# A change to a kernel

A Trainium2 kernel in Tile. Each change is traced through the code before it is run; then its result is given, and at the end why.

## The inputs

From the reference program:

~~~python
kernel_name = 'mk_gnn_preln_d1_gnn_r8_0cdbfd'
_drawn_inputs = setup_inputs
def setup_inputs(seed: int=0):
    np.random.seed(seed)
    _w = jnp.asarray
    def _rec_inputs():
        import jax
        import jax.numpy as jnp
        _gk = jax.random.key(seed)
        x = -0.0008691 + 1 * jax.random.normal(jax.random.fold_in(_gk, 1), (6250, 128), jnp.float32)
        _s = jax.random.randint(jax.random.fold_in(_gk, 2), (100000,), 0, 6250, jnp.int32)
        _d = jax.random.randint(jax.random.fold_in(_gk, 3), (100000,), 0, 6250, jnp.int32)
        _loop = jnp.arange(6250, dtype=jnp.int32)
        src = jnp.concatenate([_s, _d, _loop])
        dst = jnp.concatenate([_d, _s, _loop])
        _o = jnp.argsort(dst, stable=True)
        src = src[_o]
        dst = dst[_o]
        return (x, src, dst)
    x, src, dst = _rec_inputs()
    def _L0_gnn_setup():
        import jax, jax.numpy as jnp
        import numpy as np
        N_NODES = 1250
        N_EDGES = 80000
        IN_CH = 128
        OUT_CH = 128
        key = jax.random.key(seed)
        k1, k2, k3, k4 = jax.random.split(key, 4)
        x = jax.random.normal(k1, (N_NODES, IN_CH), dtype=jnp.float32)
        edge_index = jax.random.randint(k2, (2, N_EDGES), 0, N_NODES, dtype=jnp.int64)
        bound = 1.0 / np.sqrt(2 * IN_CH)
        W = jax.random.uniform(k3, (OUT_CH, 2 * IN_CH), dtype=jnp.float32, minval=-bound, maxval=bound)
        b = jax.random.uniform(k4, (OUT_CH,), dtype=jnp.float32, minval=-bound, maxval=bound)
        return {'x': x, 'W': W, 'b': b, 'edge_index': edge_index}
    _L0_gnn_all = _L0_gnn_setup()
    _L0_gnn_in = {k: v for k, v in _L0_gnn_all.items() if k in ('W', 'b')}
    del _L0_gnn_all
    return {'x': x, 'src': src, 'dst': dst, 'L0_gnn_W': _L0_gnn_in['W'], 'L0_gnn_b': _L0_gnn_in['b']}
def setup_inputs(seed=0):
    import zlib
    import numpy as np
    out = dict(_drawn_inputs(seed))
    spreads = {}
    factors = {}
    for name, (base, spread) in spreads.items():
        noise = np.random.default_rng([zlib.crc32(name.encode()), seed]).standard_normal(out[name].shape)
        drawn = base * np.exp(spread * noise) if base else spread * noise
        out[name] = jnp.asarray(drawn.astype(out[name].dtype))
    for name, factor in factors.items():
        out[name] = (out[name] * factor).astype(out[name].dtype)
    return out
~~~

## The kernel

This version passes the check below. Parts that the changes do not touch are left out, as marked.

~~~python
import math
from contextlib import ExitStack
import concourse.bass as bass
import concourse.tile as tile
from concourse import mybir
from concourse.masks import make_identity
F32 = mybir.dt.float32
BF16 = mybir.dt.bfloat16
I32 = mybir.dt.int32
I16 = mybir.dt.int16
F16 = mybir.dt.float16
F32R = mybir.dt.float32r
AF = mybir.ActivationFunctionType
ALU = mybir.AluOpType
PSUM = bass.MemoryType.PSUM
DRAM = bass.MemoryType.DRAM
P = 128
FMAX = float.fromhex("0x1.fffffep+127")
BMAX = float.fromhex("0x1p+125")
BIG = 1.0e38
EPS = 1e-5
MAGIC = 12582912.0
L = 125
LD = 49
WIN = 1792
REST = 512
SH = 43
U = 8
GB = 6
TL = 10
NEAR = 4
def divisor_near(n, target, most):
    return min((d for d in range(1, most + 1) if n % d == 0), key=lambda d: abs(d - target))
def gnn_kernel(tc, x, src, dst, W, b, out):
    nc = tc.nc
    N, C = x.shape
    E = src.shape[0]
    Q = N // L
    assert C == P and Q * L == N and Q <= 50 and P * LD >= N and E >= WIN
    SB = divisor_near(E, max(math.isqrt(E), 1 + E // 400), 2048)
    NB = E // SB
    assert NB <= 512
    W2 = WIN
    NBLK = W2 // P
    assert W2 % P == 0
    NS = REST
    NG = NS // U
    assert NS % U == 0
    lo = [max(0, b * P * N // E - NEAR) for b in range(NBLK)]
    hi = [min(LD - 1, (b + 1) * P * N // E + NEAR) for b in range(NBLK)]
    within_ = [[b for b in range(NBLK) if lo[b] <= d <= hi[b]] for d in range(LD)]
    NBM = max(len(w) for w in within_)
    assert all(w and w == list(range(w[0], w[-1] + 1)) for w in within_)
    assert all(w[0] >= v[0] for v, w in zip(within_, within_[1:]))
    KF = 64 + Q
    LASTD = N - (P - 1) * LD
    SPLIT = ((0, L // 16 * 16), (L // 16 * 16, L))
    V = nc.vector
    G_ = nc.gpsimd
    A_ = nc.scalar
    T_ = nc.tensor
    def at(ap, offset, pattern):
        return bass.AP(tensor=ap.tensor, offset=ap.offset + offset, ap=pattern)
    def gather(o, table, idx):
        G_.indirect_dma_start(out=o, out_offset=None, in_=table,
                              in_offset=bass.IndirectOffsetOnAxis(ap=idx, axis=0))
    with ExitStack() as ctx:
        const = ctx.enter_context(tc.tile_pool(name="const", bufs=1))
        dram = ctx.enter_context(tc.tile_pool(name="dram", bufs=1, space=DRAM))
        Bt = dram.tile([N, C], F32, name="Bt")
        At = dram.tile([N, C], F32, name="At")
        SelD = dram.tile([KF, Q, L + 1], F16, name="SelD")
        M = dram.tile([P * NS + 1, C], F32, name="M")
        M_v = M[:P * NS].rearrange("(p k) c -> p k c", k=NS)
        bad = const.tile([1, 1], I32, name="bad")
        ident = const.tile([P, P], F32, name="ident")
        with ExitStack() as body:
            body.enter_context(tc.manual_schedule())
            keep = body.enter_context(tc.tile_pool(name="keep", bufs=1))
            rows = body.enter_context(tc.tile_pool(name="rows", bufs=GB))
            identb = keep.tile([P, P], BF16, name="identb")
            Bp = keep.tile([L + 1, 2, Q, C], F32R, name="Bp")
            Sel = keep.tile([KF, Q, L + 1], F16, name="Sel")
            TQ = keep.tile([P, NBLK, P], BF16, name="TQ")
            TD = keep.tile([P, NBLK, P], BF16, name="TD")
            TV = keep.tile([P, NBLK, P], BF16, name="TV")
            Vf = [keep.tile([KF, TL * LD], F16, name=f"Vf{i}") for i in range(2)]
            vbias = keep.tile([Q, 3], F32, name="vbias")
            sbias = keep.tile([P, Q], F32, name="sbias")
            dd = keep.tile([P, LD, 1], BF16, name="dd")
            adj = keep.tile([P, 2], F32, name="adj")
            Diff = keep.tile([P, 2, P], F32, name="Diff")
            vs = keep.tile([P, TL // 2 * LD], F32, name="vs")
            ridx = keep.tile([P, REST], I32, name="ridx")
            sdl = keep.tile([P, NS], F32, name="sdl")
            slim = keep.tile([P, NS], F32, name="slim")
            badc = keep.tile([P, 16], F32, name="badc")
            ones = keep.tile([P, P], F32, name="ones")
            nbias = keep.tile([P, LD + 1], F32, name="nbias")
            ends = keep.tile([P, LD + 1], F32, name="ends")
            last_e = keep.tile([P, LD], I32, name="last_e")
            has = keep.tile([P, LD], F32, name="has")
            rowbase = keep.tile([P, 1], F32, name="rowbase")
            R48 = keep.tile([P, LD % U, C], F32, name="R48")
            Gt = [None] * NG
            state = {"gathered": 0, "ran": 0, "prev": None}
            def gather_group():
                i = state["gathered"]
                state["gathered"] = i + 1
                G = rows.tile([P, U, C], F32, name="G")
                Gt[i] = G
                for j in range(U):
                    k = i * U + j
                    gather(G[:, j], Bt[:, :], ridx[:, k:k + 1])
            def stream_step():
                k = state["ran"]
                if k == NS:
                    return
                state["ran"] = k + 1
                i, j = divmod(k, U)
                G = Gt[i]
                if state["prev"] is not None:
                    V.scalar_tensor_tensor(G[:, j], state["prev"], slim[:, k:k + 1], G[:, j],
                                           op0=ALU.min, op1=ALU.max)
                state["prev"] = G[:, j]
                if j == U - 1:
                    nc.sync.dma_start(M_v[:, i * U:i * U + U], G)
            Rt = []
            def extract(d):
                g, j = divmod(d, U)
                if j == 0:
                    Rt.append(rows.tile([P, U, C], F32, name="G") if g < LD // U else R48)
                gather(Rt[g][:, j], M[:, :], last_e[:, d:d + 1])
# ... lines 134 to 137 left out
            def onehots(t):
                if t >= len(tiles):
                    return [], []
                l0, nl = tiles[t]
                h = hots[t % 2]
                if t < 2:
                    oneh[t] = (h.tile([P, Q + 1, NBLK, TL], BF16, name="OHQ"),
                               h.tile([P, (LD - 1) * NBM * TL + NBLK * TL], BF16, name="OHD"))
                else:
                    oneh[t] = oneh[t - 2]
                oq, od = oneh[t]
                ls = slice(l0, l0 + nl)
                def ends_():
                    for a, f in ((0, 1.0), (Q, -1.0)):
                        G_.memset(oq[:, a], f)
                def sgn(a):
                    A_.activation(oq[:, a, :, :nl], TQ[:, :, ls], AF.Sign, scale=2.0, bias=sbias[:, a:a + 1])
                def val_of(d):
                    bs_ = slice(within_[d][0], within_[d][-1] + 1)
                    o = od[:, d * NBM * TL:d * NBM * TL + NBLK * TL].rearrange("p (b l) -> p b l", l=TL)
                    V.scalar_tensor_tensor(o[:, bs_, :nl], TD[:, bs_, ls], float(d + 1), TV[:, bs_, ls],
                                           op0=ALU.is_equal, op1=ALU.mult)
                def val_last():
                    def every(ap):
                        return ap.rearrange("p (o b) -> p o b", o=1).to_broadcast([P, LD, NBLK])
                    od_last = oneh["last"] = accp.tile([P, LD, NBLK], BF16, name="od_last")
                    V.tensor_tensor(od_last, every(TD[:, :, P - 1]), dd.to_broadcast([P, LD, NBLK]), ALU.is_equal)
                    V.tensor_tensor(od_last, od_last, every(TV[:, :, P - 1]), ALU.mult)
                if t < 2:
                    ends_()
                return [lambda a=a: sgn(a) for a in range(1, Q)], \
                       [lambda d=d: val_of(d) for d in range(LD)] + [val_last] * (t == len(tiles) - 1)
# ... lines 170 to 190 left out
                def out_():
                    for r in (0, 64):
                        A_.copy(vs[r:r + Q + 1, :m], st["v"][r:r + Q + 1, :m])
                def diff():
                    for j in range(2):
                        T_.matmul(st["v"][:, j * m:j * m + m], Diff[:, j], vs[:, :m], start=True, stop=True)
                def rows_u():
                    A_.activation(f[:Q, :n], st["v"][:Q, :n], AF.Identity, bias=vbias[:, 0:1])
                def rows_t():
                    A_.activation(st["v"][:Q, :n], st["v"][:Q, :n], AF.Square, bias=vbias[:, 1:2])
                    A_.activation(f[64:64 + Q, :n], st["v"][:Q, :n], AF.Identity, scale=0.5, bias=vbias[:, 2:3])
                return [lambda k=k, b_=b_, o=o: mat(k, b_, o) for k in range(nl // 2) for b_ in range(NBLK)
                        for o in (0, 1)], [out_, diff, rows_u, rows_t]
            with ExitStack() as pre:
                pool = pre.enter_context(tc.tile_pool(name="pre", bufs=1))
                cmp_ = ExitStack()
                work = cmp_.enter_context(tc.tile_pool(name="work", bufs=3, side="right"))
                ps_d = pre.enter_context(tc.tile_pool(name="ps_d", bufs=1, space=PSUM))
                ps_t = pre.enter_context(tc.tile_pool(name="ps_t", bufs=1, space=PSUM))
                ps_m = pre.enter_context(tc.tile_pool(name="ps_m", bufs=3, space=PSUM))
                dup = ps_d.tile([P, W2], F32, name="dup")
                lasts_i = pool.tile([1, NB], I32, name="lasts_i")
# ... lines 213 to 218 left out
                def load_x(g, engines):
                    n = min(U, Q - g * U)
                    if g not in xg:
                        xg[g] = rows.tile([P, U, C], F32, name="G") if n == U else pool.tile([P, n, C], F32, name="xt")
                    for e, (p0, p1) in zip(engines, SPLIT):
                        e.dma_start(xg[g][p0:p1, :n], x_q[p0:p1, g * U:g * U + n])
                load_x(0, (nc.sync, A_))
                w_sb = pool.tile([P, 2 * C], F32, name="w_sb")
                A_.dma_start(w_sb, W)
                load_x(1, (nc.sync, A_))
                b_sb = pool.tile([1, C], F32, name="b_sb")
                A_.dma_start(b_sb, at(b, 0, [[C, 1], [1, C]]))
                load_x(2, (nc.sync, A_))
                thr = pool.tile([P, 1], F32, name="thr")
# ... lines 233 to 235 left out
                eps = pool.tile([L, 1], F32, name="eps")
# ... lines 237 to 239 left out
                negid = pool.tile([P, P], F32R, name="negid")
                V.tensor_scalar_mul(negid, ident, -1.0)
                onesb = pool.tile([3, P], BF16, name="onesb")
                V.memset(onesb, 1.0)
                rr = pool.tile([KF, L + 1], F32, name="rr")
                part = pool.tile([KF, 1], F32, name="part")
                on = pool.tile([KF, 2], F32, name="on")
                r64 = pool.tile([KF, L + 1], F32, name="r64")
                cm = pool.tile([KF, L + 1], F16, name="cm")
                G_.iota(rr, pattern=[[1, L + 1]], base=-63, channel_multiplier=0, allow_small_or_imprecise_dtypes=True)
                dg = pool.tile([Q, 2, L + 1], F16, name="dg")
# ... lines 251 to 254 left out
                none = pool.tile([1, 3, C], F32, name="none")
                for i, v in enumerate((float.fromhex("-0x1.ffep+127"), 0.0, -FMAX / 2)):
                    G_.memset(none[:, i], v)
                lasts_f = pool.tile([1, NB], F32, name="lasts_f")
                V.tensor_copy(lasts_f, lasts_i)
                p = ps_m.tile([P, 512], F32, name="pm")
                T_.matmul(p[:, :NB], ones[:1, :], lasts_f, start=True, stop=True)
                junk = pool.tile([P, WIN], BF16, name="junk")
                below = pool.tile([P, 1], F32, name="below")
                below_i = pool.tile([P, 1], I32, name="below_i")
                within = pool.tile([P, 1], F32, name="within")
                begin = pool.tile([P, 1], F32, name="begin")
                begin_i = pool.tile([P, 1], I32, name="begin_i")
# ... lines 268 to 270 left out
                dwin = pool.tile([P, WIN], I32, name="dwin")
                swin = pool.tile([P, WIN], I32, name="swin")
                blk = swin[:, :SB]
                gather(blk, dst.rearrange("(b s) -> b s", s=SB), below_i[:, 0:1])
                LOb = work.tile([P, W2], BF16, name="LOb", bufs=1)
                HIb = work.tile([P, W2], BF16, name="HIb", bufs=1)
# ... lines 277 to 279 left out
                kk = pool.tile([P, REST], F32, name="kk")
                stats = pool.tile([L, Q, 6], F32, name="stats")
                mv = pool.tile([L, Q, 2], F32, name="mv")
                rstd = pool.tile([L, Q], F32, name="rstd")
                nmr = pool.tile([L, Q], F32, name="nmr")
                def moments(g):
                    for q in range(g * U, min(g * U + U, Q)):
                        V.bn_stats(stats[:, q], xg[g][:L, q % U])
                    for q in range(g * U, min(g * U + U, Q)):
                        V.bn_aggr(mv[:, q], stats[:, q])
                def group(g):
                    return slice(g * U, min(g * U + U, Q))
                def scales_a(g):
                    A_.activation(rstd[:, group(g)], mv[:, group(g), 1], AF.Sqrt, bias=eps)
                def scales_b(g):
                    r = rstd[:, group(g)]
                    V.reciprocal(r, r)
                    V.scalar_tensor_tensor(nmr[:, group(g)], mv[:, group(g), 0], -1.0, r, op0=ALU.mult, op1=ALU.mult)
                w12 = pool.tile([P, C], F32, name="w12")
# ... lines 299 to 309 left out
                bb = pool.tile([1, 3, C], BF16, name="bb")
                bl = pool.tile([1, C], F32, name="bl")
                b3 = pool.tile([3, 2, C], BF16, name="b3")
# ... lines 313 to 318 left out
                qa = pool.tile([P, W2], F32, name="qa")
# ... lines 320 to 330 left out
                xg[3] = rows.tile([P, U, C], F32, name="G")
# ... lines 332 to 336 left out
                pb = ps_m.tile([P, 512], F32, name="pm")
                T_.matmul(pb[:1, :P], begin, ident, start=True, stop=True)
                bs = pool.tile([1, 2 * P - 1], F32, name="bs")
                wT = pool.tile([P, 2 * C], F32, name="wT")
                p = ps_m.tile([P, 512], F32, name="pm")
# ... lines 342 to 350 left out
                for g in (1, 2):
                    scales_b(g)
                G_.memset(Sel.rearrange("p q m -> p (q m)").bitcast(F32), 0.0)
                G_.iota(kk, pattern=[[1, REST]], base=1, channel_multiplier=0, allow_small_or_imprecise_dtypes=True)
                for v in Vf:
                    G_.memset(v, 1.0)
                G_.iota(sbias, pattern=[[-2, Q]], base=1, channel_multiplier=0, allow_small_or_imprecise_dtypes=True)
                G_.memset(Diff, 0.0)
                G_.memset(vs, 0.0)
                for k, f in ((0, 0.5), (1, -0.5), (64, 0.5), (65, -0.5)):
                    o = Diff[:, k // 64, :Q]
                    G_.affine_select(out=o, in_=o, compare_op=ALU.not_equal, fill=f, base=-k, pattern=[[-1, Q]],
                                     channel_multiplier=1)
                G_.iota(dd[:, :, 0], pattern=[[1, LD]], base=1, channel_multiplier=0, allow_small_or_imprecise_dtypes=True)
                G_.memset(adj, 0.0)
                for j, f in enumerate((100.0, -100.0)):
                    G_.affine_select(out=adj[:, j:j + 1], in_=adj[:, j:j + 1], compare_op=ALU.not_equal, fill=f,
                                     base=1 - P, pattern=[[0, 1]], channel_multiplier=1)
                G_.iota(nbias, pattern=[[-2, LD + 1]], base=-1, channel_multiplier=0,
                        allow_small_or_imprecise_dtypes=True)
                G_.iota(rowbase, pattern=[[1, 1]], base=0, channel_multiplier=NS, allow_small_or_imprecise_dtypes=True)
                for i, v in enumerate((62.0, 61.5, -0.125)):
                    G_.memset(vbias[:, i:i + 1], v)
                G_.dma_start(SelD, Sel)
                for i, k in enumerate((0, 64)):
                    G_.dma_start(at(SelD, k * Q * (L + 1), [[(Q + 1) * (L + 1), Q], [1, L + 1]]), dg[:, i])
                for q in range(2):
                    G_.dma_start(SelD[Q + q:Q + q + 1], cm[Q + q:Q + q + 1].rearrange("p (o m) -> p o m", o=1)
                                      .to_broadcast([1, Q, L + 1]))
                G_.dma_start(Sel, SelD)
                dlf = dwin.bitcast(F32)
                dlc = pool.tile([P, WIN], BF16, name="dlc")
                q16 = pool.tile([P, W2], BF16, name="q16")
                KA = work.tile([P, 64 + W2], I16, name="KA", bufs=1)
                KB = work.tile([P, 64 + W2], I16, name="KB", bufs=1)
                first = pool.tile([P, W2], BF16, name="first")
                val = pool.tile([P, W2], BF16, name="val")
                csum = pool.tile([P, W2], F16, name="csum")
                nres = pool.tile([P, 1], F32, name="nres")
                def count(e, s):
                    for c0 in range(0, W2, 512):
                        c1 = min(c0 + 512, W2)
                        T_.matmul(dup[:, c0:c1], identb, e[:, c0:c1], start=s == 1, stop=s == SH + 3)
                def shift(s):
                    e = work.tile([P, W2], BF16, name="eq")
                    i1 = KB[:, 65 - s:65 - s + W2] if s % 2 else KA[:, 64 - s:64 - s + W2]
                    V.tensor_tensor(e, KA[:, 64:], i1, ALU.is_equal)
                    count(e, s)
                def deep():
                    s = SH + 1
                    e = work.tile([P, W2], BF16, name="eq")
                    V.memset(e[:, :s], 0.0)
                    V.tensor_tensor(e[:, s:], dlc[:, s:], dlc[:, :W2 - s], ALU.is_equal)
                    count(e, s)
                def off(j, bound, op, s):
                    e = work.tile([P, W2], BF16, name="eq")
                    V.scalar_tensor_tensor(e, dlc, adj[:, j:j + 1], bound, op0=ALU.add, op1=op)
                    count(e, s)
                def turned(s, t, b0):
                    g = min(4, NBLK - b0)
                    pt = ps_m.tile([P, 4, P], BF16, name="ptb", tag="pm")
                    for j in range(g):
                        T_.transpose(pt[:, j], s[:, (b0 + j) * P:(b0 + j + 1) * P], identb)
                    A_.copy(t[:, b0:b0 + g], pt[:, :g])
                res = junk
                pk = dwin
                sh_ = qa.bitcast(I32)
                def move(i):
                    n = W2 - (1 << i)
                    V.tensor_scalar(sh_[:, :n], pk[:, 1 << i:], 1 << (19 + i), None, op0=ALU.bitwise_and)
                    V.copy_predicated(pk[:, :n], sh_[:, :n], pk[:, 1 << i:])
                def spread():
                    V.tensor_scalar(ridx, pk[:, :REST], 8191, None, op0=ALU.bitwise_and)
                    V.tensor_scalar(nres, csum[:, W2 - 1:W2], -1.0, float(W2), op0=ALU.mult, op1=ALU.add)
                    V.tensor_scalar(sh_[:, :REST], pk[:, :REST], 13, 63, op0=ALU.logical_shift_right,
                                    op1=ALU.bitwise_and)
                    V.tensor_scalar(kk, kk, nres, 63.0, op0=ALU.is_gt, op1=ALU.mult)
                    V.tensor_tensor(sdl, sh_[:, :REST], kk, ALU.max)
                    s = slim[:, 1:NS]
                    V.tensor_tensor(s, sdl[:, 1:NS], sdl[:, :NS - 1], ALU.is_equal)
                    V.tensor_scalar(s, s, -0.5, FMAX, op0=ALU.add, op1=ALU.mult)
                ln = ExitStack()
                lw = ln.enter_context(tc.tile_pool(name="lw", bufs=2))
                st = {}
                pts = ps_t.tile([P, 2, 2, P], F32, name="pt")
                def norm(i, j):
                    q = 2 * i + j
                    if j == 0:
                        st["xn", i] = lw.tile([L, 2, C], F32, name="xn")
                        st["pt", i] = pts[:, i % 2]
                    A_.activation(st["xn", i][:, j], xg[q // U][:L, q % U], AF.Identity, scale=rstd[:, q:q + 1],
                                  bias=nmr[:, q:q + 1])
                def turn(i):
                    for j in range(2):
                        T_.transpose(st["pt", i][:, j, :L], st["xn", i][:, j], ident[:L, :L])
                def relu(i):
                    st["hT", i] = lw.tile([P, 2, P], F32, name="hT")
                    A_.activation(st["hT", i][:, :, :L], st["pt", i][:, :, :L], AF.Relu)
                def weigh(i, j):
                    if j == 0:
                        st["pm", i] = ps_m.tile([P, 2, 2 * C], F32, name="pm")
                    pm = st["pm", i]
                    T_.matmul(pm[:L, j], st["hT", i][:, j, :L], wT, start=j == 0, stop=False, skip_group_check=True)
                    if j == 1:
                        T_.matmul(pm[:L, :, C:], onesb[:, :L], b3, start=False, stop=False, skip_group_check=True)
                def keep_all(i):
                    if i % 2 == 0:
                        st["ba", i // 2] = lw.tile([L, 4, 2 * C], F32, name="ba", bufs=2)
                    A_.copy(st["ba", i // 2][:, i % 2 * 2:i % 2 * 2 + 2], st["pm", i][:L])
                def piece(i, e):
                    A_.copy(Bp[:L, e, 2 * i:2 * i + 2], st["pm", i][:L, :, :C])
                def less(i, e):
                    T_.matmul(st["pm", i][:L, :, :C], negid[:L, :L], Bp[:L, e, 2 * i:2 * i + 2], start=False,
                              stop=True, skip_group_check=True)
                def store(i):
                    if i % 2 or i == NH - 1:
                        q0, q1 = i // 2 * 4, 2 * i + 2
                        for o, c in ((Bt_q, 0), (At_q, C)):
                            for p0, p1 in SPLIT:
                                nc.sync.dma_start(o[p0:p1, q0:q1], st["ba", i // 2][p0:p1, :q1 - q0, c:c + C])
                NH = Q // 2
                made = {"ln": 0}
                def step():
                    i = made["ln"]
                    new, mid_, old = i < NH, 0 <= i - 1 < NH, 0 <= i - 2 < NH
                    made["ln"] = i + 1
                    if mid_:
                        relu(i - 1)
                        weigh(i - 1, 0)
                    if old:
                        piece(i - 2, 0)
                        keep_all(i - 2)
                        less(i - 2, 0)
                    if new:
                        norm(i, 0)
                        norm(i, 1)
                    if mid_:
                        weigh(i - 1, 1)
                    if old:
                        piece(i - 2, 1)
                        store(i - 2)
                    if new:
                        turn(i)
# ... lines 494 to 523 left out
                hots.append(hotx.enter_context(tc.tile_pool(name="hot0", bufs=1, side="right", reuse_waits="tile")))
                signs, vals = onehots(0)
                V.tensor_scalar(val, dlc, 1.0, None, op0=ALU.is_ge)
                V.tensor_scalar(first, dlc, float(LD), None, op0=ALU.is_le)
                V.tensor_tensor(val, val, first, ALU.mult)
                V.scalar_tensor_tensor(first, dup, 0.0, val, op0=ALU.is_equal, op1=ALU.mult)
                V.tensor_tensor(res, val, first, ALU.subtract)
                V.scalar_tensor_tensor(qa, q16, float(-L), swin, op0=ALU.mult, op1=ALU.add)
                V.scalar_tensor_tensor(val, qa, float(-L), first, op0=ALU.add, op1=ALU.mult)
                for n in range(2):
                    for f in signs[n * 12:n * 12 + 12]:
# ... lines 535 to 538 left out
                for g in (5, 6):
                    moments(g)
                    scales_a(g)
                V.tensor_scalar(first, res, -1.0, 1.0, op0=ALU.mult, op1=ALU.add)
                V.tensor_tensor_scan(csum, first, first, 0.0, op0=ALU.add, op1=ALU.max)
                for g in (5, 6):
                    scales_b(g)
                f_ = first[:, 1:]
                V.scalar_tensor_tensor(f_, dlf[:, 1:], 1.0, dlf[:, :WIN - 1], op0=ALU.mult, op1=ALU.is_lt,
                                       accum_out=badc[:, 0:1])
                V.scalar_tensor_tensor(f_, dlf[:, 1:], -1.0, dlf[:, :WIN - 1], op0=ALU.add, op1=ALU.is_gt,
                                       accum_out=badc[:, 2:3])
                V.scalar_tensor_tensor(pk, dlc, 8192.0, swin, op0=ALU.mult, op1=ALU.add)
                V.tensor_tensor(sh_, csum, res, ALU.mult)
                V.tensor_scalar(sh_, sh_, 19, None, op0=ALU.logical_shift_left)
                V.tensor_tensor(pk, pk, sh_, ALU.bitwise_or)
                for n in range(2):
                    for f in signs[24 + n * 13:37 + n * 13]:
# ... lines 557 to 560 left out
                bank0 = ps_m.tile([P, 512], F32, name="pm")
# ... lines 562 to 567 left out
                        step()
                    if 3 <= i < 7:
                        rest[i - 3]()
                while made["ln"] < NH + 2:
                    step()
                spread()
                ln.close()
                while state["gathered"] < 2:
                    gather_group()
                V.tensor_scalar(badc[:, 1:2], nres, float(REST), None, op0=ALU.is_gt)
                V.tensor_tensor(bs[:, P:], bs[:, 1:P], bs[:, :P - 1], ALU.subtract)
                V.tensor_scalar(junk[:1, :P - 1], bs[:, P:], float(WIN), None, op0=ALU.is_ge, op1=ALU.add,
                                accum_out=badc[:1, 3:4])
                V.tensor_scalar(badc[:1, 4:5], bs[:, P - 1:P], float(E - WIN), None, op0=ALU.is_lt)
                V.tensor_scalar(badc[:1, 6:7], bs[:, 0:1], 0.0, None, op0=ALU.is_gt)
                V.tensor_scalar(badc[:1, 8:9], lasts_f[:, NB - 1:NB], float(N - 1), None, op0=ALU.is_lt)
                for c, t, n, v in ((5, nmr, Q, float.fromhex("0x1p10")), (7, w_sb, 2 * C, float.fromhex("0x1p90")), (9, b_sb, C, float.fromhex("0x1p90"))):
                    o = badc[:t.shape[0], c:c + 1]
                    o2 = badc[:t.shape[0], c + 6:c + 7]
                    V.tensor_scalar(junk[:t.shape[0], :n], t, v, None, op0=ALU.is_le, op1=ALU.add, accum_out=o)
                    V.tensor_scalar(junk[:t.shape[0], :n], t, -v, None, op0=ALU.is_ge, op1=ALU.add, accum_out=o2)
                    for a in (o, o2):
                        V.tensor_scalar(a, a, -1.0, float(n), op0=ALU.mult, op1=ALU.add)
            with ExitStack() as main:
                accp = main.enter_context(tc.tile_pool(name="accp", bufs=1, reuse_waits="tile"))
                acc = accp.tile([P, P * LD], F32, name="acc")
                hots.append(hotx.enter_context(tc.tile_pool(name="hot1", bufs=1, side="right", reuse_waits="tile")))
                mid = ExitStack()
                ohp = mid.enter_context(tc.tile_pool(name="ohp", bufs=3, reuse_waits="tile"))
                two = mid.enter_context(tc.tile_pool(name="two", bufs=2, reuse_waits="tile"))
                ps_z = mid.enter_context(tc.tile_pool(name="ps_z", bufs=3, space=PSUM, reuse_waits="tile"))
                ps_s = mid.enter_context(tc.tile_pool(name="ps_s", bufs=2, space=PSUM, reuse_waits="tile"))
                ps_v = mid.enter_context(tc.tile_pool(name="ps_v", bufs=1, space=PSUM, reuse_waits="tile"))
                pairs = [(t, i) for t in range(len(tiles)) for i in range(0, Q, 2)]
                NP_ = Q // 2
                def z_and_onehot(t, i):
                    n = cols[t]
                    oh = ohp.tile([L + 1, 2, 512], F32R, name="oh")
                    for j in range(2):
                        z = ps_z.tile([L + 1, 512], F32, name="z")
                        T_.matmul(z[:, :n], Sel[:, i + j], Vf[t % 2][:, :n], start=True, stop=True)
                        A_.activation(oh[:, j, :n], z[:, :n], AF.Relu)
                    return oh
                def some(fs, left):
                    for f in fs[:math.ceil(len(fs) / max(left, 1))]:
                        fs.pop(0)()
                def sign(c):
                    dump = two.tile([P, NS], BF16, name="dump", bufs=1)
                    A_.activation(dump, sdl, AF.Sign, scale=2.0, bias=nbias[:, c:c + 1], accum_out=ends[:, c:c + 1])
                def load_xo():
                    d0 = (adds[-1][1] if adds else 0)
                    d1 = min(d0 + XG, LD)
                    xo = fin.tile([P, XG, C], F32, name="xo", bufs=2)
                    if d1 > LASTD:
                        V.memset(xo[96:], 0.0)
                    for p0, p1, g in ((0, P - 16, d1), (P - 16, P - 1, d1), (P - 1, P, min(d1, LASTD))):
                        if g > d0:
                            nc.sync.dma_start(xo[p0:p1, :g - d0],
                                              at(x, (p0 * LD + d0) * C, [[LD * C, p1 - p0], [1, (g - d0) * C]]))
                    adds.append((d0, d1, xo))
                def add_xo(n):
                    d0, d1, xo = adds[n]
                    V.tensor_add(xa[:, d0:d1], xa[:, d0:d1], xo[:, :d1 - d0])
                oh = z_and_onehot(*pairs[0])
                soon, hot_fs = list(onehots(1)), [[], []]
                mats, rest = [], []
                def due(k):
                    return min(NS, int(2.05 * min(k, NP_) + 1.6 * max(k - NP_, 0)))
                XG = 13
                adds = []
                xa = None
                acc2 = None
                for k, (t, i) in enumerate(pairs):
                    n = cols[t]
                    left = NP_ - i // 2
                    if i == 0:
                        acc2 = two.tile([P, 2, 512], F32, name="acc2")
                        if t == len(tiles) - 1:
                            hotx.close()
                            fin = main.enter_context(tc.tile_pool(name="fin", bufs=3, side="right",
                                                                  reuse_waits="tile"))
                            xa = fin.tile([P, LD, C], F32, name="xa", bufs=1)
                            V.memset(xa[96:, LASTD:], 0.0)
                            for p0, p1, g in ((0, P - 16, LD), (P - 16, P - 1, LD), (P - 1, P, LASTD)):
                                nc.sync.dma_start(xa[p0:p1, :g], at(At, p0 * LD * C, [[LD * C, p1 - p0], [1, g * C]]))
                        new_products = products(t + 1, lambda: ps_v.tile([P, 512], F32, name="pv"))
                        mats, rest = new_products or ([], [])
# ... lines 655 to 658 left out
                    if (t or not (soon[0] or soon[1])) and i // 2 % 2 == 0:
                        some(mats, (left - 4) / 2)
                    nxt = z_and_onehot(*pairs[k + 1]) if k + 1 < len(pairs) else None
                    for f in rest[:1 if not mats and rest else 0]:
                        rest.pop(0)()
                    ps = ps_s.tile([P, 2, 512], F32, name="ps")
                    for j in range(2):
                        for e in range(2):
                            T_.matmul(ps[:, j, :n], Bp[:, e, i + j], oh[:, j, :n], start=e == 0, stop=e == 1)
                    if i == 0:
                        V.tensor_copy(acc2[:, :, :n], ps[:, :, :n])
                    else:
                        V.tensor_tensor(acc2[:, :, :n], acc2[:, :, :n], ps[:, :, :n], ALU.max)
                    while state["ran"] < due(k + 1):
                        if state["gathered"] < NG and state["ran"] >= (state["gathered"] - GB + 1) * U:
                            gather_group()
                        stream_step()
                    if state["ran"] == NS and not Rt:
                        for d in range(LD):
                            extract(d)
                    if xa is not None and i in (16, 32):
                        load_xo()
                    for fs in soon:
# ... lines 682 to 685 left out
                    if i == Q - 2:
                        c0 = tiles[t][0] * LD
                        V.tensor_tensor(acc[:, c0:c0 + n].rearrange("p (k two d) -> p two k d", two=2, d=LD),
                                        *(acc2[:, j, :n].rearrange("p (two k d) -> p two k d", two=2, d=LD)
                                          for j in range(2)), ALU.max)
                    if k % 4 == 0 and 0 <= k // 4 - NP_ // 2 <= LD:
                        sign(k // 4 - NP_ // 2)
                    if k // 4 - NP_ // 2 == LD + 1 and k % 4 == 0:
                        V.tensor_scalar(ends, ends, -0.5, 0.5 * NS, op0=ALU.mult, op1=ALU.add)
                        V.tensor_tensor(has, ends[:, 1:], ends[:, :LD], ALU.is_gt)
                        V.tensor_scalar(ends, ends, -1.0, 0.0, op0=ALU.add, op1=ALU.max)
                        V.tensor_scalar(ends, ends, rowbase, float(-P * NS), op0=ALU.add, op1=ALU.add)
                        V.tensor_tensor(has, has, ends[:, 1:], ALU.mult)
                        V.tensor_scalar_add(last_e, has, float(P * NS))
                assert state["ran"] == NS and len(Rt) == 1 + LD // U
                mid.close()
                ps_f = main.enter_context(tc.tile_pool(name="ps_f", bufs=4, space=PSUM, reuse_waits="tile"))
                p = ps_f.tile([P, 4, P], F32, name="pf")
                T_.matmul(p[:1, 0, :16], ones[:, :1], badc, start=True, stop=True)
                acc_v = acc.rearrange("c (p d) -> c d p", d=LD)
                for n in range(2):
                    add_xo(n)
                    load_xo()
                for d0 in range(0, LD, U):
                    g = min(U, LD - d0)
                    if d0 + g > adds[1][1] >= d0:
                        add_xo(2)
                        add_xo(3)
                    o = fin.tile([P, U, C], F32, name="o", bufs=2)
                    for j0 in range(0, g, 4):
                        j1 = min(j0 + 4, g)
                        pf = ps_f.tile([P, 4, P], F32, name="pf")
                        for j in range(j0, j1):
                            T_.transpose(pf[:, j - j0], acc_v[:, d0 + j], ident)
                        V.tensor_tensor(o[:, j0:j1], Rt[d0 // U][:, j0:j1], pf[:, :j1 - j0], ALU.max)
                    if d0 == 0:
                        bsum = fin.tile([1, 1], F32, name="bsum", bufs=1)
# ... lines 723 to 732 left out
        EB = divisor_near(E, P, P)
        beyond = nc.values_load(bad[0:1, 0:1], min_val=0, max_val=1 << 24)
        with tc.If(beyond > 0):
            with tc.tile_pool(name="any", bufs=1) as pool, tc.tile_pool(name="any2", bufs=2) as work, \
                    tc.tile_pool(name="ps_a", bufs=2, space=PSUM) as ps_a:
                BT = pool.tile([P, N], F32, name="BT")
                best = pool.tile([P, N], F32, name="best")
                V.memset(best, -FMAX)
                for n in range(Q):
                    t = work.tile([L, C], F32, name="t")
                    nc.sync.dma_start(t, Bt[n * L:(n + 1) * L, :])
                    p = ps_a.tile([P, P], F32, name="pa")
                    T_.transpose(p[:, :L], t, ident[:L, :L])
                    V.tensor_copy(BT[:, n * L:(n + 1) * L], p[:, :L])
                sd = pool.tile([1, 2, EB], I32, name="sd")
# ... lines 748 to 755 left out
                for n in range(Q):
                    R = work.tile([L, C], F32, name="R")
                    a = work.tile([L, C], F32, name="a")
                    xo = work.tile([L, C], F32, name="xo")
                    none = work.tile([L, C], F32, name="none")
                    mask = work.tile([L, C], I32, name="mask")
                    nc.sync.dma_start(a, At[n * L:(n + 1) * L, :])
                    nc.sync.dma_start(xo, x[n * L:(n + 1) * L, :])
                    p = ps_a.tile([P, P], F32, name="pa")
# ... lines 765 to 771 left out
_INS = ["x", "src", "dst", "L0_gnn_W", "L0_gnn_b"]
def kernel(**inputs):
# ... lines 774 to 778 left out
    for name in _INS:
        a = np.ascontiguousarray(inputs[name])
        arrays[f"in_{name}"] = a
        args.append(nc.dram_tensor(f"in_{name}", a.shape, mybir.dt.from_np(a.dtype), kind="ExternalInput").ap())
    args.append(nc.dram_tensor("out_x", inputs["x"].shape, F32, kind="ExternalOutput").ap())
# ... lines 784 to 788 left out
~~~

## The check

Each version is built for the chip and then run in the instruction-level simulator with its race detector on. The run must end, and the outputs must be finite and agree with the reference within bounds. A version can fail by a data race, a semaphore race, a deadlock, NaN or inf, wrong values, a read of memory that it has not written, or a refusal by the build. The simulator fills memory that was never written with NaN and refuses most reads of bytes that still belong to an earlier tile. Tile gives a tile its slot at its first write; tiles of one tag take their slots in the order in which the code first writes them, while other ready work may be reordered; a deadlock over slots is found when the kernel is built. The race detector takes semaphore waits and drains, with what follows from them, as order. Queue order serves between TensorE's matmuls and transposes, except in the row-tile case below; on another engine it does not order a compute instruction's write after an earlier compute instruction's read, whatever the distance. It also counts as data races, when nothing orders them, two engines on one PSUM bank and 32-partition quadrant, reads included; two matmuls from different row tiles of one tiling mode into one bank and quadrant; and two Pool instructions in which different Q7 cores both read or both write the same 16 partitions, the cores being counted from each operand's start partition. A wait on an engine's compute instruction covers its earlier compute instructions. Most reads of SBUF or PSUM bytes last written under another tensor's name are refused, padding included.

## Change 1, to the kernel above

~~~diff
--- before.py
+++ after.py
@@ -24,6 +24,9 @@
 LD = 49
 WIN = 1792
 REST = 512
+LEAST = 256
+KL = 440
+HEAD = 64
 SH = 43
 U = 8
 GB = 6
@@ -43,7 +46,7 @@
     W2 = WIN
     NBLK = W2 // P
     assert W2 % P == 0
-    NS = REST
+    NS = KL
     NG = NS // U
     assert NS % U == 0
     lo = [max(0, b * P * N // E - NEAR) for b in range(NBLK)]
@@ -71,6 +74,8 @@
         At = dram.tile([N, C], F32, name="At")
         SelD = dram.tile([KF, Q, L + 1], F16, name="SelD")
         M = dram.tile([P * NS + 1, C], F32, name="M")
+        rest_list = dram.tile([P * (NS + 8)], I32, name="rest_list")
+        assert 1 + P * NS + REST <= P * (NS + 8)
         M_v = M[:P * NS].rearrange("(p k) c -> p k c", k=NS)
         bad = const.tile([1, 1], I32, name="bad")
         ident = const.tile([P, P], F32, name="ident")
@@ -91,8 +96,8 @@
             adj = keep.tile([P, 2], F32, name="adj")
             Diff = keep.tile([P, 2, P], F32, name="Diff")
             vs = keep.tile([P, TL // 2 * LD], F32, name="vs")
-            ridx = keep.tile([P, REST], I32, name="ridx")
-            sdl = keep.tile([P, NS], F32, name="sdl")
+            ridx = keep.tile([P, NS], I32, name="ridx")
+            sdl = keep.tile([P, REST], F32, name="sdl")
             slim = keep.tile([P, NS], F32, name="slim")
             badc = keep.tile([P, 16], F32, name="badc")
             ones = keep.tile([P, P], F32, name="ones")
@@ -101,6 +106,9 @@
             last_e = keep.tile([P, LD], I32, name="last_e")
             has = keep.tile([P, LD], F32, name="has")
             rowbase = keep.tile([P, 1], F32, name="rowbase")
+            head_i = keep.tile([P, 1], I32, name="head_i")
+            head = keep.tile([P, C], F32, name="head")
+            tail = keep.tile([P, C], F32, name="tail")
             R48 = keep.tile([P, LD % U, C], F32, name="R48")
             Gt = [None] * NG
             state = {"gathered": 0, "ran": 0, "prev": None}
@@ -368,7 +376,15 @@
                                      base=1 - P, pattern=[[0, 1]], channel_multiplier=1)
                 G_.iota(nbias, pattern=[[-2, LD + 1]], base=-1, channel_multiplier=0,
                         allow_small_or_imprecise_dtypes=True)
-                G_.iota(rowbase, pattern=[[1, 1]], base=0, channel_multiplier=NS, allow_small_or_imprecise_dtypes=True)
+                G_.memset(tail, 0.0)
+                part0 = pool.tile([P, 1], F32, name="part0")
+                G_.iota(part0, pattern=[[1, 1]], base=-1, channel_multiplier=NS, allow_small_or_imprecise_dtypes=True)
+                lower = pool.tile([P, P], F32, name="lower")
+                G_.affine_select(out=lower, in_=ones, compare_op=ALU.is_gt, fill=0.0, base=0, pattern=[[1, P]],
+                                 channel_multiplier=-1)
+                G_.memset(slim, 0.0)
+                G_.dma_start(at(rest_list, 0, [[NS, P], [1, NS]]), slim.bitcast(I32))
+                G_.dma_start(at(rest_list, P * NS, [[8, P], [1, 8]]), slim[:, :8].bitcast(I32))
                 for i, v in enumerate((62.0, 61.5, -0.125)):
                     G_.memset(vbias[:, i:i + 1], v)
                 G_.dma_start(SelD, Sel)
@@ -387,6 +403,8 @@
                 val = pool.tile([P, W2], BF16, name="val")
                 csum = pool.tile([P, W2], F16, name="csum")
                 nres = pool.tile([P, 1], F32, name="nres")
+                base_i = pool.tile([P, 1], I32, name="base_i")
+                heads = pool.tile([P, 1], F32, name="heads")
                 def count(e, s):
                     for c0 in range(0, W2, 512):
                         c1 = min(c0 + 512, W2)
@@ -415,20 +433,49 @@
                 res = junk
                 pk = dwin
                 sh_ = qa.bitcast(I32)
+                words = sh_[:, :REST]
+                parts = sh_[:, REST:REST + NS + 1]
                 def move(i):
                     n = W2 - (1 << i)
                     V.tensor_scalar(sh_[:, :n], pk[:, 1 << i:], 1 << (19 + i), None, op0=ALU.bitwise_and)
                     V.copy_predicated(pk[:, :n], sh_[:, :n], pk[:, 1 << i:])
+                def bases():
+                    V.tensor_scalar(nres, csum[:, W2 - 1:W2], -1.0, float(W2), op0=ALU.mult, op1=ALU.add)
+                    pn = ps_m.tile([P, 512], F32, name="pm")
+                    T_.matmul(pn[:, 0:1], lower, nres, start=True, stop=True)
+                    V.tensor_copy(rowbase, pn[:, 0:1])
+                    V.tensor_tensor(badc[:, 14:15], rowbase, nres, ALU.add)
+                    V.tensor_scalar(badc[:, 14:15], badc[:, 14:15], float(P * NS), None, op0=ALU.is_gt)
+                    V.tensor_scalar_min(rowbase, rowbase, float(P * NS))
+                    V.tensor_scalar_add(base_i, rowbase, 1.0)
+                    V.tensor_scalar(badc[:, 1:2], nres, float(REST), None, op0=ALU.is_gt)
+                    V.tensor_scalar(badc[:P - 1, 10:11], nres[:P - 1], float(LEAST), None, op0=ALU.is_lt)
+                    V.tensor_scalar(kk, kk, nres, 63.0, op0=ALU.is_gt, op1=ALU.mult)
+                def scatter(n):
+                    G_.indirect_dma_start(out=rest_list.rearrange("(e o) -> e o", o=1),
+                                          out_offset=bass.IndirectOffsetOnAxis(ap=base_i[:, 0:1], axis=0),
+                                          in_=words[:, :n], in_offset=None)
                 def spread():
-                    V.tensor_scalar(ridx, pk[:, :REST], 8191, None, op0=ALU.bitwise_and)
-                    V.tensor_scalar(nres, csum[:, W2 - 1:W2], -1.0, float(W2), op0=ALU.mult, op1=ALU.add)
-                    V.tensor_scalar(sh_[:, :REST], pk[:, :REST], 13, 63, op0=ALU.logical_shift_right,
-                                    op1=ALU.bitwise_and)
-                    V.tensor_scalar(kk, kk, nres, 63.0, op0=ALU.is_gt, op1=ALU.mult)
-                    V.tensor_tensor(sdl, sh_[:, :REST], kk, ALU.max)
-                    s = slim[:, 1:NS]
-                    V.tensor_tensor(s, sdl[:, 1:NS], sdl[:, :NS - 1], ALU.is_equal)
-                    V.tensor_scalar(s, s, -0.5, FMAX, op0=ALU.add, op1=ALU.mult)
+                    V.tensor_scalar(words, pk[:, :REST], 13, 63, op0=ALU.logical_shift_right, op1=ALU.bitwise_and)
+                    V.tensor_tensor(sdl, words, kk, ALU.max)
+                    V.tensor_scalar(words, sdl, thr, None, op0=ALU.add)
+                    V.tensor_scalar(words, words, 13, None, op0=ALU.logical_shift_left)
+                    V.tensor_scalar(pk[:, :REST], pk[:, :REST], 8191, None, op0=ALU.bitwise_and)
+                    V.tensor_tensor(words, words, pk[:, :REST], ALU.bitwise_or)
+                    scatter(REST)
+                    scatter(LEAST)
+                    nc.sync.dma_start(parts, at(rest_list, 0, [[NS, P], [1, NS + 1]]))
+                def parted():
+                    V.tensor_scalar(ridx, parts[:, 1:], 8191, None, op0=ALU.bitwise_and)
+                    V.tensor_scalar(parts, parts, 13, None, op0=ALU.logical_shift_right)
+                    V.tensor_tensor(slim, parts[:, 1:], parts[:, :NS], ALU.is_equal)
+                    V.tensor_scalar(slim, slim, -0.5, FMAX, op0=ALU.add, op1=ALU.mult)
+                    V.tensor_copy(kk[:, :NS], parts[:, 1:])
+                    V.tensor_scalar(junk[:, :NS], kk[:, :NS], kk[:, 0:1], None, op0=ALU.is_equal, op1=ALU.add,
+                                    accum_out=heads)
+                    V.tensor_scalar(badc[:, 12:13], heads, float(HEAD), None, op0=ALU.is_gt)
+                    V.tensor_scalar_min(heads, heads, float(HEAD))
+                    V.tensor_tensor(head_i, heads, part0, ALU.add)
                 ln = ExitStack()
                 lw = ln.enter_context(tc.tile_pool(name="lw", bufs=2))
                 st = {}
@@ -543,6 +590,7 @@
                 V.tensor_tensor_scan(csum, first, first, 0.0, op0=ALU.add, op1=ALU.max)
                 for g in (5, 6):
                     scales_b(g)
+                bases()
                 f_ = first[:, 1:]
                 V.scalar_tensor_tensor(f_, dlf[:, 1:], 1.0, dlf[:, :WIN - 1], op0=ALU.mult, op1=ALU.is_lt,
                                        accum_out=badc[:, 0:1])
@@ -568,13 +616,10 @@
                         step()
                     if 3 <= i < 7:
                         rest[i - 3]()
+                spread()
                 while made["ln"] < NH + 2:
                     step()
-                spread()
                 ln.close()
-                while state["gathered"] < 2:
-                    gather_group()
-                V.tensor_scalar(badc[:, 1:2], nres, float(REST), None, op0=ALU.is_gt)
                 V.tensor_tensor(bs[:, P:], bs[:, 1:P], bs[:, :P - 1], ALU.subtract)
                 V.tensor_scalar(junk[:1, :P - 1], bs[:, P:], float(WIN), None, op0=ALU.is_ge, op1=ALU.add,
                                 accum_out=badc[:1, 3:4])
@@ -588,6 +633,9 @@
                     V.tensor_scalar(junk[:t.shape[0], :n], t, -v, None, op0=ALU.is_ge, op1=ALU.add, accum_out=o2)
                     for a in (o, o2):
                         V.tensor_scalar(a, a, -1.0, float(n), op0=ALU.mult, op1=ALU.add)
+                parted()
+                while state["gathered"] < 2:
+                    gather_group()
             with ExitStack() as main:
                 accp = main.enter_context(tc.tile_pool(name="accp", bufs=1, reuse_waits="tile"))
                 acc = accp.tile([P, P * LD], F32, name="acc")
@@ -612,7 +660,7 @@
                     for f in fs[:math.ceil(len(fs) / max(left, 1))]:
                         fs.pop(0)()
                 def sign(c):
-                    dump = two.tile([P, NS], BF16, name="dump", bufs=1)
+                    dump = two.tile([P, REST], BF16, name="dump", bufs=1)
                     A_.activation(dump, sdl, AF.Sign, scale=2.0, bias=nbias[:, c:c + 1], accum_out=ends[:, c:c + 1])
                 def load_xo():
                     d0 = (adds[-1][1] if adds else 0)
@@ -632,7 +680,7 @@
                 soon, hot_fs = list(onehots(1)), [[], []]
                 mats, rest = [], []
                 def due(k):
-                    return min(NS, int(2.05 * min(k, NP_) + 1.6 * max(k - NP_, 0)))
+                    return min(NS, int(2.05 * min(k, NP_) + 1.5 * max(k - NP_, 0)))
                 XG = 13
                 adds = []
                 xa = None
@@ -673,7 +721,14 @@
                         if state["gathered"] < NG and state["ran"] >= (state["gathered"] - GB + 1) * U:
                             gather_group()
                         stream_step()
+                        if state["ran"] == 2 * HEAD:
+                            gather(head, M[:, :], head_i[:, 0:1])
                     if state["ran"] == NS and not Rt:
+                        nc.sync.dma_start(tail[1:], state["prev"][:P - 1])
+                        V.scalar_tensor_tensor(head, tail, slim[:, 0:1], head, op0=ALU.min, op1=ALU.max)
+                        G_.indirect_dma_start(out=M[:, :],
+                                              out_offset=bass.IndirectOffsetOnAxis(ap=head_i[:, 0:1], axis=0),
+                                              in_=head, in_offset=None)
                         for d in range(LD):
                             extract(d)
                     if xa is not None and i in (16, 32):
@@ -691,11 +746,11 @@
                     if k % 4 == 0 and 0 <= k // 4 - NP_ // 2 <= LD:
                         sign(k // 4 - NP_ // 2)
                     if k // 4 - NP_ // 2 == LD + 1 and k % 4 == 0:
-                        V.tensor_scalar(ends, ends, -0.5, 0.5 * NS, op0=ALU.mult, op1=ALU.add)
+                        V.tensor_scalar(ends, ends, -0.5, 0.5 * REST, op0=ALU.mult, op1=ALU.add)
                         V.tensor_tensor(has, ends[:, 1:], ends[:, :LD], ALU.is_gt)
                         V.tensor_scalar(ends, ends, -1.0, 0.0, op0=ALU.add, op1=ALU.max)
                         V.tensor_scalar(ends, ends, rowbase, float(-P * NS), op0=ALU.add, op1=ALU.add)
-                        V.tensor_tensor(has, has, ends[:, 1:], ALU.mult)
+                        V.scalar_tensor_tensor(has, ends[:, 1:], 0.0, has, op0=ALU.min, op1=ALU.mult)
                         V.tensor_scalar_add(last_e, has, float(P * NS))
                 assert state["ran"] == NS and len(Rt) == 1 + LD // U
                 mid.close()
~~~

### Trace

1. Hunks in order.
 - Constants: `LEAST`=256, `KL`=440, `HEAD`=64; `NS` 512→440, `NG` 64→55.
 - New DRAM tile `rest_list`, 128·448 = 57344 words; `M` shrinks to 56321 rows.
 - `ridx` and `slim` narrow to 440, `sdl` stays 512; `head_i`, `head`, `tail` join `keep`.
 - The `rowbase` iota goes; `tail` memset, `part0`, `lower`, `slim` memset and two DMAs zeroing `rest_list` come in.
 - `base_i`, `heads`; `words` and `parts` are views of `qa`; `bases`, `scatter`, a new `spread`, `parted`.
 - Call order: `bases` after the scan, `spread` before the last `step()` calls, `parted` before the gathers.
 - `dump` width, `due` slope 1.5, head gather at `ran`==128, boundary fix before `extract`, `ends` arithmetic.

2. Zero fill. `[[NS, P], [1, NS]]` covers words 0..56319; the second DMA starts at 56320 and covers 8·128 = 1024 words, up to 57343. Every word is written, and `G_.memset(slim, 0.0)` feeds both. The later V write of `slim` is a write after a DMA read, which Tile's access history covers.

3. Prefix sum. `lower[k, m]` keeps `ones` where m−k > 0, so the matmul gives the sum of `nres[k]` for k<m, an exclusive prefix. Counts are at most 1792, exact in F16 `csum` and in fp32. `pn` takes the `pm` tag with three slots; between `step()` calls the printed pipeline leaves one `pm` live. It is read by one V copy and freed. The write of `ones` is in left-out lines; two other uses read row 0 and column 0.

4. Does one scatter write an element twice? Yes: each partition writes 512 words at `base_i[p]`, while the next base is only `nres[p]` further. The Trainium skill's DMA rules warn that overlapping destination rows of one DMA leave an undefined mix. Take `nres` = 430: row p covers 0..511, row p+1 starts at 430, so 82 words are doubtful. With `nres` ≥ 256 the doubtful words lie in the first 256 of row p+1, and row p+2 starts at 512 or later. `scatter(LEAST)` rewrites precisely the first 256 of every row, and those rows do not overlap. It is a second DMA on the same tile, so Tile puts a completion wait between them. Words 256..`nres`−1 have one writer. Partition 127 has no successor, hence `badc[:P - 1, 10:11]`. The end is bounded: 1+56320+512 = 56833 ≤ 57344.

5. Scatter form: table `(e o) -> e o` with o=1 and 512 words per index. The row step is one element, so the index is an element offset. Printed lines show a gather with matching row length only; the windowed load into `dwin` is left out. A builder limit here remains possible.

6. Keys. `words` = `sdl`+`thr`, shifted by 13, with the source in the low bits. The init of `thr` is left out; an integer start such as p·49 makes keys global, at most about 6286, and 6286·8192 is below 2^31. Pads are 63 and sit past `nres`.

7. Partition read-back. `parts[p, 0..440]` is list word p·440 + 0..440; word 0 is zero and rank r is word 1+r, so `parts[:, 1:]` is ranks p·440+k and `M` row r matches. `slim[:, 0]` compares with the previous partition's last key. `words` ends at column 511 and `parts` starts at 512, inside 1792. `ridx` has 440 columns, read up to k=439.

8. Does everything fit? Each node has about 33 edges in 50 blocks: distinct = 50 − 49·e^(−0.64) ≈ 24.2, leaving 8.84, about 55250 in all, spread about 150. Capacity is 56320, so `badc[:, 14:15]` stays 0. A full partition holds about 433, between 256 and 512.

9. What about the list's unused end? Rank 127·440 = 55880 lies past 55250. Partition 127's 512-word row ends near 55250−239+512 ≈ 55523, so `parts[127]` holds the zero fill, key 0 throughout. Then `heads[127]` = 440 > 64 and `badc[127, 12]` = 1. If the left-out sum counts column 12, as the reading of all 16 columns suggests, `bad` is positive and `tc.If(beyond > 0)` runs. That path rebuilds the result from `Bt`, `At` and `x`, none of which the change alters. It costs time, with E=206250 edges; wrong values do not follow from the printed lines. The clamp to 64 keeps `head_i` at 55880+63, in bounds.

10. Head fix. `head_i` = `heads` + p·440 − 1, the last row of the first run. At `ran`==128 groups 0..15 are stored, so rows k<64 exist; the gather reads `M` after those stores by Tile's tracking. At the end `tail[1:]` takes `prev[:127]`; `tail[0]` is 0 from the memset and `slim[0, 0]` is a large negative, so the min discards it. The scatter indices are distinct per partition. `extract` follows in program order and gathers `M` behind it.

11. Is `last_e` ready before `extract`? NP_=25, so NP_//2=12 and `last_e` is written at k = 4·62 = 248. `due` reaches 440 when 51.25+1.5x ≥ 440, x=260, k=284. So 248 precedes 284. With `TL`=10, 13 tiles give 325 pairs if `tiles` covers 128; the assertion holds.

12. Slots of `rows`: 55 groups in 6 slots. `gather_group` needs `ran` ≥ (gathered−5)·8, so the overwritten slot's group is already streamed. The six extract tiles come after group 54's store and the tail DMA; neither waits for Pool work behind them, so no cycle.

13. `ends`: `0.5 * REST` matches the 512 columns of `sdl`. Then `min(ends, 0)` times `has` plus 56320 gives the row, or the spare row when empty. Rank 10 gives 10−56320+56320 = 10.

14. `badc` columns 10, 12 and 14 collide with no other (5, 7, 9, 11, 13, 15, 0–4, 6, 8). The final matmul read all 16 before, so they have an earlier fill. The V instructions use legal operands, and the DMAs touch no PSUM.

15. Weighing. The riskiest access is the overlapping first scatter, closed by `scatter(LEAST)` with the `LEAST` check. What remains open is the fallback path, likely taken because of step 9: its length in simulation and its left-out lines. No printed line gives a certain fault, so a pass is forecast with reserve; a timeout is next.

Verdict before the run: it passes the check (chance of passing: 62 in 100).

### Result

The version failed with a data race.

~~~text
RaceCondition: Single-core race (core 0)
WRITE(rest_list_64) without proper synchronization with prior op WRITE(rest_list_64) that updates DMASW3_49 to 32, but this WRITE only waited on DMASW3_49 >= 16. Both are SDMA packets (numbered per (queue, engine) ring, over the whole run, in the order their producers registered them): prior is packet #11 on SWDGE queue 0 (qPoolDynamic) engine 0; current is packet #12 on SWDGE queue 0 (qPoolDynamic) engine 0: same ring (engine 0), but no packet from #11 up to (not including) #12 carries DMB or WB, and a bit on the later packet itself orders nothing before it. Remedy: DMB or WB on the earlier p [cut]
Prior Instruction I-1560 :  PL DMACopy wait:S[DVE_49]>=301 out=[dt.int32@rest_list_64_set:[[1, 57344], [1, 1]]] in=[dt.int32@qa_252_set:[[1792, 128], [1, 512]], dt.int32@base_i_379_set:[[1, 128], [1, 1]], R[Pool_last_index_1558]] queue=qPoolDynamic mode=Copy oob_is_err=True cce_op=AluOpType.bypass single_packet=False ant_dge_precooked=False  update:S[DMASW3_49]+=16
Current Instruction I-1560 :  PL DMACopy wait:S[DVE_49]>=301 out=[dt.int32@rest_list_64_set:[[1, 57344], [1, 1]]] in=[dt.int32@qa_252_set:[[1792, 128], [1, 512]], dt.int32@base_i_379_set:[[1, 128], [1, 1]], R[Pool_last_index_1558]] queue=qPoolDynamic mode=Copy oob_is_err=True cce_op=AluOpType.bypass single_packet=False ant_dge_precooked=False  update:S[DMASW3_49]+=16
~~~

## Trying a fix

Step 4 found these overlapping rows but dismissed them. Packets #11 and #12 both belong to I-1560, whose input `[1, 512]` is `scatter(REST)`; the later `scatter(LEAST)` cannot order them. A repair must separate rows inside each DMA: two 256-word halves, upper first. The head scatter's rows are distinct.

~~~diff
--- before.py
+++ after.py
@@ -404,5 +404,6 @@
                 csum = pool.tile([P, W2], F16, name="csum")
                 nres = pool.tile([P, 1], F32, name="nres")
-                base_i = pool.tile([P, 1], I32, name="base_i")
+                base_i = pool.tile([P, 2], I32, name="base_i")
+                assert REST == 2 * LEAST
                 heads = pool.tile([P, 1], F32, name="heads")
                 def count(e, s):
@@ -448,12 +449,13 @@
                     V.tensor_scalar(badc[:, 14:15], badc[:, 14:15], float(P * NS), None, op0=ALU.is_gt)
                     V.tensor_scalar_min(rowbase, rowbase, float(P * NS))
-                    V.tensor_scalar_add(base_i, rowbase, 1.0)
+                    for h in range(2):
+                        V.tensor_scalar_add(base_i[:, h:h + 1], rowbase, float(1 + h * LEAST))
                     V.tensor_scalar(badc[:, 1:2], nres, float(REST), None, op0=ALU.is_gt)
                     V.tensor_scalar(badc[:P - 1, 10:11], nres[:P - 1], float(LEAST), None, op0=ALU.is_lt)
                     V.tensor_scalar(kk, kk, nres, 63.0, op0=ALU.is_gt, op1=ALU.mult)
-                def scatter(n):
+                def scatter(h):
                     G_.indirect_dma_start(out=rest_list.rearrange("(e o) -> e o", o=1),
-                                          out_offset=bass.IndirectOffsetOnAxis(ap=base_i[:, 0:1], axis=0),
-                                          in_=words[:, :n], in_offset=None)
+                                          out_offset=bass.IndirectOffsetOnAxis(ap=base_i[:, h:h + 1], axis=0),
+                                          in_=words[:, h * LEAST:(h + 1) * LEAST], in_offset=None)
                 def spread():
                     V.tensor_scalar(words, pk[:, :REST], 13, 63, op0=ALU.logical_shift_right, op1=ALU.bitwise_and)
@@ -463,6 +465,6 @@
                     V.tensor_scalar(pk[:, :REST], pk[:, :REST], 8191, None, op0=ALU.bitwise_and)
                     V.tensor_tensor(words, words, pk[:, :REST], ALU.bitwise_or)
-                    scatter(REST)
-                    scatter(LEAST)
+                    scatter(1)
+                    scatter(0)
                     nc.sync.dma_start(parts, at(rest_list, 0, [[NS, P], [1, NS + 1]]))
                 def parted():
~~~

With every count before partition 127 at least 256, starts lie at least 256 apart, so neither DMA overlaps itself. The lower halves, issued second and waiting on the first, restore every word that a previous row's pads covered. The last written word stays within 56833. The new column of `base_i` costs little. The main remaining risk is step 9: unused list words may send the run into the long fallback, whose edge loop is left out. Chance of passing: 63 in 100.

The patched version passed the check.

The run confirms the forecast: with two disjoint 256-word halves the race is gone, the build accepts `scatter(1)` and `scatter(0)`, and the outputs agree in the simulator; the patched version was not run on a chip. The patch cures the fault and keeps the shared list. It gives up a free choice of `LEAST`, now fixed by `assert REST == 2 * LEAST`. The pass does not show whether the fallback of step 9 ran. No other printed scatter needs mending.

## Why change 1 failed

The deciding rule is in the Trainium skill (DMA rules): no semaphore wait can go between two writes of one DMA, so each destination element has to be named once in it. A wait can stand only between two DMAs, which is where the patched version leaves the overlap.

Before the change each partition kept its list in its own row of `ridx`, and no printed line scattered it.

On a chip the old order should still give the right words (not run). After the first DMA's full completion, `scatter(LEAST)` rewrites every doubtful word, and words 256 to `nres`−1 have one writer. By the code and the completion-semaphore rule, likely only the checker objects.

The trace in hindsight. Step 4 found the cause and let it go. "Does one scatter write an element twice? Yes" already describes a data race. The step then argued from the final values, which `scatter(LEAST)` repairs, and assumed that this closes the matter. The check lists "a data race" as a failure whatever is written later. Step 15 repeated the error: "closed by `scatter(LEAST)`".

Step 8's estimate stands: about 55250 in all, below 56320. By step 9 partition 127 then reads zero fill. The patch leaves the `heads` lines alone, and nothing printed shows whether the patched version takes the fallback; if it does, the pass shows that the fallback ends and agrees with the reference. Step 5's doubt ended with the build accepting the scatter.

To carry over. When one indirect DMA scatters rows longer than the distance between their destination indices, count it as unordered writes of the same words, even if a later DMA rewrites them. Check row length against index spacing within each DMA separately.
